# A change to a kernel

A Trainium2 kernel in Tile for eight cores. Each change is traced through the code before it is run; then its result is given, and at the end why.

## The inputs

From the reference program:

~~~python
kernel_name = 'mk_adj_resnorm_d1_adj_r2_83be5f'
_drawn_inputs = setup_float32
def setup_float32(seed: int=0):
    np.random.seed(seed)
    _w = jnp.asarray
    def _rec_inputs():
        import jax
        import jax.numpy as jnp
        _gk = jax.random.key(0)
        x = -0.0005207 + 1.001 * jax.random.normal(jax.random.fold_in(_gk, 1), (4096, 256), jnp.float32)
        _a = jax.random.bernoulli(jax.random.fold_in(_gk, 2), 0.000488281, (4096, 4096))
        _af = _a.astype(jnp.float32)
        adj = _af
        return (x, adj)
    x, adj = _rec_inputs()
    def _L0_gnn_setup():
        import jax, jax.numpy as jnp
        import numpy as np
        N = 2048
        INPUT_DIM = 256
        KEY_DIM = 64
        OUT_DIM = 256
        N_HEADS = 8
        def _xavier_normal(key, shape, gain):
            fan_in, fan_out = (shape[-2], shape[-1])
            std = gain * (2.0 / (fan_in + fan_out)) ** 0.5
            return jax.random.normal(key, shape, dtype=jnp.float32) * std
        key = jax.random.key(0)
        kx, ka, kk, kq, kv, ko = jax.random.split(key, 6)
        gain = 2.0 ** 0.5
        node_matrix = jax.random.normal(kx, (N, INPUT_DIM), dtype=jnp.float32)
        adjacency_matrix = jax.random.randint(ka, (N, N), 0, 2).astype(jnp.float32)
        Wks = _xavier_normal(kk, (N_HEADS, INPUT_DIM, KEY_DIM), gain)
        Wqs = _xavier_normal(kq, (N_HEADS, INPUT_DIM, KEY_DIM), gain)
        Wvs = _xavier_normal(kv, (N_HEADS, INPUT_DIM, KEY_DIM), gain)
        Wo = _xavier_normal(ko, (N_HEADS, KEY_DIM, OUT_DIM), gain)
        return {'node_matrix': node_matrix, 'adjacency_matrix': adjacency_matrix, 'Wks': Wks, 'Wqs': Wqs, 'Wvs': Wvs, 'Wo': Wo}
    _L0_gnn_all = _L0_gnn_setup()
    _L0_gnn_in = {k: v for k, v in _L0_gnn_all.items() if k in ('Wks', 'Wqs', 'Wvs', 'Wo')}
    del _L0_gnn_all
    return {'x': x, 'adj': adj, 'L0_gnn_Wks': _L0_gnn_in['Wks'], 'L0_gnn_Wqs': _L0_gnn_in['Wqs'], 'L0_gnn_Wvs': _L0_gnn_in['Wvs'], 'L0_gnn_Wo': _L0_gnn_in['Wo']}
def setup_float32(seed=0):
    import zlib
    import numpy as np
    out = dict(_drawn_inputs(seed))
    spreads = {}
    factors = {}
    for name, (base, spread) in spreads.items():
        noise = np.random.default_rng([zlib.crc32(name.encode()), seed]).standard_normal(out[name].shape)
        drawn = base * np.exp(spread * noise) if base else spread * noise
        out[name] = jnp.asarray(drawn.astype(out[name].dtype))
    for name, factor in factors.items():
        out[name] = (out[name] * factor).astype(out[name].dtype)
    return out
def setup_inputs():
    return {k: jnp.asarray(v).astype(jnp.bfloat16) for k, v in setup_float32(0).items()}
~~~

## The kernel

This version passes the check below.

~~~python
import numpy as np
import concourse.bass as bass
import concourse.tile as tile
from concourse import mybir
from concourse.libnrt import PhysicalAddress, get_dma_mask_from_physical, logical_to_physical_core_id
F32 = mybir.dt.float32
BF = mybir.dt.bfloat16
F16 = mybir.dt.float16
I32 = mybir.dt.int32
U32 = mybir.dt.uint32
A = mybir.AluOpType
ACTF = mybir.ActivationFunctionType
AX = mybir.AxisListType
N = 4096
D = 256
H = 8
KD = 64
HK = 512
R = 512
T = 4
E = 336
EC = 3
EW = EC * 128
NB = 16
W = 256
G = 4
S = 16
NSM = 24
RAW0 = (127 + 8) * 256
EPS = 1e-5
def input_shard_spec():
    return {"adj": (("core_a", "core_b", "hbm"), None)}
CB_EYE, CB_TRI, CB_BLK, CB_II, CB_IO, CB_F16, CB_F32, CB_N = 0, 128, 256, 288, 416, 672, 672 + 352, 672 + 352 + 8
def _consts(nc):
    import ml_dtypes
    bf = ml_dtypes.bfloat16
    cb = np.zeros((128, CB_N), dtype=bf)
    eye = np.eye(128, dtype=np.float32)
    cb[:, CB_EYE:CB_EYE + 128] = eye.astype(bf)
    cb[:, CB_TRI:CB_TRI + 128] = np.triu(np.ones((128, 128), np.float32), 1).astype(bf)
    blk = np.zeros((128, 4, H), np.float32)
    for c in range(4):
        for p in range(128):
            blk[p, c, (c * 128 + p) // KD] = 1.0
    cb[:, CB_BLK:CB_BLK + 32] = blk.reshape(128, 32).astype(bf)
    cb[:, CB_II:CB_II + 128] = np.arange(1, 129).astype(bf)
    cb[:, CB_IO:CB_IO + W] = np.arange(W).astype(bf)
    f16 = np.zeros((128, E + S), np.float16)
    f16[:, :E] = np.arange(E)
    f16[:, E:E + S] = np.arange(S)
    cb[:, CB_F16:CB_F16 + E + S] = f16.view(bf)
    f32 = np.zeros((128, 4), np.float32)
    for c in range(EC):
        f32[:, c] = c * 128 + np.arange(128)
    f32[:, 3] = np.arange(128) + 1
    cb[:, CB_F32:CB_F32 + 8] = f32.view(bf)
    sr = np.zeros((8, 128, T), np.float32)
    for r in range(8):
        for t in range(T):
            sr[r, :, t] = RAW0 + r * R + t * 128 + np.arange(128)
    return nc.inline_tensor(cb, name="kc_cb"), nc.inline_tensor(sr, name="kc_sr")
def kernel(tc, ins, outs):
    nc = tc.nc
    x, adj = ins["x"], ins["adj"]
    wk, wq, wv, wo = (ins["L0_gnn_" + n] for n in ("Wks", "Wqs", "Wvs", "Wo"))
    out = outs[0]
    cd, srd = _consts(nc)
    pid = nc.partition_id()
    P = 128
    V = nc.vector
    from contextlib import ExitStack
    with ExitStack() as es:
        es.enter_context(nc.allow_low_precision(reason="small integers are exact"))
        cp = es.enter_context(tc.tile_pool(name="cp", bufs=1))
        eb = es.enter_context(tc.tile_pool(name="eb", bufs=4))
        sb = es.enter_context(tc.tile_pool(name="sb", bufs=2))
        psm = es.enter_context(tc.psum_pool(name="psm", bufs=3))
        psb = es.enter_context(tc.psum_pool(name="psb", bufs=2))
        ps1 = es.enter_context(tc.psum_pool(name="ps1", bufs=1))
        cb = cp.tile([P, CB_N], BF, name="cb")
        selfr = cp.tile([P, T], F32, name="selfr")
        xo = cp.tile([P, T, D], BF, name="xo")
        adjs = cp.tile([P, T, N], BF, name="adjs")
        wks = cp.tile([P, H, 2, KD], BF, name="wks")
        wqs = cp.tile([P, H, 2, KD], BF, name="wqs")
        wvs = cp.tile([P, H, 2, KD], BF, name="wvs")
        wos = cp.tile([P, 4, D], BF, name="wos")
        land = cp.tile([P, T, 8, D], BF, name="land")
        yn = cp.tile([P, T, D], BF, name="yn")
        epst = cp.tile([P, 1], F32, name="epst")
        def load_adj(t):
            for hf in range(2):
                nc.sync.dma_start(adjs[:, t, hf * 2048:(hf + 1) * 2048],
                                  adj[t * 128:(t + 1) * 128, hf * 2048:(hf + 1) * 2048])
        def load_w(wt, wd):
            nc.sync.dma_start(wt[:], wd[:, :, :].rearrange("h (p c) k -> p h c k", c=2))
        nc.sync.dma_start(cb[:], cd[:, :])
        load_adj(0)
        load_adj(1)
        nc.sync.dma_start(xo[:], x[bass.ds(pid * R, R), :].rearrange("(t p) d -> p t d", p=128))
        nc.sync.dma_start(selfr[:], srd[bass.ds(pid, 1), :, :].rearrange("o p t -> (o p) t"))
        load_adj(2)
        load_w(wqs, wq)
        load_w(wks, wk)
        load_adj(3)
        load_w(wvs, wv)
        for c in range(4):
            nc.sync.dma_start(wos[:, c, :], wo[:, 16 * c:16 * (c + 1), :].rearrange("h k o -> k h o"))
        ident = cb[:, CB_EYE:CB_EYE + 128]
        tri2 = cb[:, CB_TRI:CB_TRI + 128]
        blk = cb[:, CB_BLK:CB_BLK + 32].rearrange("p (c h) -> p c h", c=4)
        iota_i = cb[:, CB_II:CB_II + 128]
        iota_w = cb[0:1, CB_IO:CB_IO + W]
        iota_e2 = cb[:, CB_F16:CB_F16 + E].bitcast(F16)
        iota_s2 = cb[:, CB_F16 + E:CB_F16 + E + S].bitcast(F16)
        cf2 = cb[:, CB_F32:CB_F32 + 6].bitcast(F32)
        pidx = cb[:, CB_F32 + 6:CB_F32 + 8].bitcast(F32)
        V.memset(epst[:], EPS)
        ones1 = cp.tile([1, 128], BF, name="ones1")
        V.memset(ones1[:], 1.0)
        pkw = cp.tile([P, NB, 128], BF, name="pkw")
        for b in range(NB):
            V.tensor_scalar(pkw[:, b, :], ident, float(2.0 ** b * W), None, A.mult)
        nc.scalar.preload_act_table_set("natural_log_exp_and_others")
        st_ = [dict() for _ in range(T)]
        words = cp.tile([P, T, G * 8], F32, name="words")
        res3 = cp.tile([P, T, 2, G * 8], I32, name="res3")
        deg = cp.tile([P, T], BF, name="deg")
        scnt = cp.tile([P, T], F32, name="scnt")
        mj_all = cp.tile([P, T, EC, S + 1], F32, name="mj_all")
        nc.gpsimd.memset(mj_all[:], 2048.0)
        r16_all = cp.tile([P, T, S + 2], F16, name="r16_all")
        w3_all = cp.tile([P, T, 32], F32, name="w3_all")
        zmax = cp.tile([P, T], F32, name="zmax")
        oh_all = cp.tile([P, T, EW], BF, name="oh_all")
        nc.gpsimd.memset(oh_all[:, :, E:EW], 0.0)
        xd_all = cp.tile([P, 2, 2, EW], BF, name="xd_all")
        nc.gpsimd.memset(xd_all[:, :, :, E:EW], 0.0)
        pr_all = cp.tile([P, 2, 4, EW], BF, name="pr_all")
        nc.gpsimd.memset(pr_all[:, :, :, E:EW], 0.0)
        def ext(t):
            s = st_[t]
            pk = ps1.tile([P, W], F32, name="pk", tag="pk")
            nc.tensor.matmul(pk[:], ones1[:], iota_w, start=True, stop=False)
            for b in range(NB):
                nc.tensor.matmul(pk[:], pkw[:, b, :], adjs[:, t, b * W:(b + 1) * W], start=False, stop=(b == NB - 1))
            wd = words[:, t]
            for g in range(G):
                V.max(wd[:, g * 8:(g + 1) * 8], pk[:, g * 64:(g + 1) * 64])
            hh = eb.tile([P, 3, 32], I32, name="hh")
            w1 = eb.tile([P, 32], F32, name="w1")
            w2 = eb.tile([P, 32], F32, name="w2")
            wi = eb.tile([P, 32], I32, name="wi")
            nn = eb.tile([P, 32], I32, name="nn")
            V.tensor_single_scalar(hh[:, 0, :], wd.bitcast(I32), 0x7F800000, A.bitwise_and)
            V.tensor_copy(wi[:], wd)
            V.tensor_tensor(w1[:], wd, hh[:, 0, :].bitcast(F32), A.subtract)
            V.tensor_single_scalar(nn[:], wi[:], 255, A.bitwise_and)
            V.tensor_single_scalar(hh[:, 1, :], w1[:].bitcast(I32), 0x7F800000, A.bitwise_and)
            V.tensor_tensor(w2[:], w1[:], hh[:, 1, :].bitcast(F32), A.subtract)
            V.tensor_single_scalar(hh[:, 2, :], w2[:].bitcast(I32), 0x7F800000, A.bitwise_and)
            V.tensor_tensor(w3_all[:, t, :], w2[:], hh[:, 2, :].bitcast(F32), A.subtract)
            jr = eb.tile([P, 3, 32], I32, name="jr")
            V.scalar_tensor_tensor(jr[:], hh[:], 15, nn[:].unsqueeze(1).to_broadcast([P, 3, 32]),
                                   A.logical_shift_right, A.bitwise_or)
            js = eb.tile([P, S], F32, name="js")
            jf = jr[:].rearrange("p l s -> p (l s)")
            V.max(js[:, 0:8], jf)
            jj2 = eb.tile([P, 96], F32, name="jj2")
            V.match_replace(jj2[:], js[:, 0:8], jf, 0.0)
            V.max(js[:, 8:16], jj2[:])
            vd = eb.tile([P, S], F32, name="vd")
            V.tensor_scalar(vd[:], js[:], float(RAW0) - 0.5, None, A.is_gt, A.add, accum_out=deg[:, t:t + 1])
            r16 = r16_all[:, t]
            V.tensor_scalar(r16[:, 0:S], js[:], float(RAW0 + 2048), None, A.subtract)
            pe = ps1.tile([P, 64], F32, name="pe", tag="sme")
            nc.tensor.matmul(pe[:, 60:61], tri2, deg[:, t:t + 1], start=True, stop=True)
            ab = eb.tile([P, E], mybir.dt.int16, name="ab")
            V.tensor_scalar(ab[:], iota_e2, pe[:, 60:61], None, A.subtract)
            V.tensor_copy(r16[:, S:S + 1], pe[:, 60:61])
            oh = oh_all[:, t]
            V.tensor_scalar(oh[:, 0:E], ab[:].bitcast(mybir.dt.uint16), deg[:, t:t + 1], None, A.is_lt)
            pa = pe[:, 0:EC * (S + 2)].rearrange("p (c s) -> p c s", c=EC)
            for c in range(EC):
                nc.tensor.matmul(pa[:, c, :], oh[:, c * 128:(c + 1) * 128], r16, start=True, stop=True)
            rank = eb.tile([P, EC], F32, name="rank")
            V.tensor_tensor(rank[:], cf2, pa[:, :, S], A.subtract)
            ms = eb.tile([P, EC, S], F32, name="ms")
            V.tensor_tensor(ms[:], iota_s2.unsqueeze(1).to_broadcast([P, EC, S]),
                            rank[:].unsqueeze(2).to_broadcast([P, EC, S]), A.is_equal)
            V.tensor_tensor(mj_all[:, t, :, 0:S], ms[:], pa[:, :, 0:S], A.mult)
            ji = eb.tile([P, EC], I32, name="ji")
            V.tensor_reduce(ji[:], mj_all[:, t], AX.X, A.add)
            rowe = eb.tile([P, EC], F32, name="rowe")
            V.tensor_copy(rowe[:], pa[:, :, S + 1])
            xe = eb.tile([P, EC, D], BF, name="xe")
            for c in range(EC):
                nc.gpsimd.indirect_dma_start(
                    out=xe[:, c, :], out_offset=None, in_=x[:, :],
                    in_offset=bass.IndirectOffsetOnAxis(ap=ji[:, c:c + 1], axis=0))
            oht = eb.tile([P, EC, 128], BF, name="oht")
            for c in range(EC):
                V.tensor_scalar(oht[:, c, :], iota_i, rowe[:, c:c + 1], None, A.is_equal)
            sc = eb.tile([P, S], F32, name="sc")
            V.tensor_scalar(sc[:], js[:], selfr[:, t:t + 1], None, A.is_equal, A.add, accum_out=scnt[:, t:t + 1])
            s.update(oh=oh, xe=xe, oht=oht)
        for t in range(T):
            V.tensor_copy(r16_all[:, t, S + 1:S + 2], pidx)
        for t in range(T):
            ext(t)
        wkr = cp.tile([P, 2, HK], BF, name="wkr")
        for c in range(2):
            V.tensor_copy(wkr[:, c, :].rearrange("p (h k) -> p h k", h=H), wks[:, :, c, :])
        wvr = cp.tile([P, 2, HK], BF, name="wvr")
        for c in range(2):
            V.tensor_copy(wvr[:, c, :].rearrange("p (k h) -> p h k", h=H), wvs[:, :, c, :])
        nxo = cp.tile([P, T, D], BF, name="nxo")
        V.tensor_scalar(nxo[:], xo[:], -1.0, None, A.mult)
        xT = cp.tile([P, 2, R], BF, name="xT")
        for t in range(T):
            pt = psm.tile([P, 2, 128], BF, name="pt", tag="mm")
            for c in range(2):
                nc.tensor.transpose(pt[:, c, :], xo[:, t, :].rearrange("p (d c) -> p c d", c=2)[:, c, :], ident)
            nc.scalar.copy(xT[:, :, t * 128:(t + 1) * 128], pt[:])
        Q = cp.tile([P, T, HK], BF, name="Q")
        for t in range(T):
            pq = psm.tile([P, HK], F32, name="pq", tag="mm")
            for c in range(2):
                nc.tensor.matmul(pq[:], xT[:, c, t * 128:(t + 1) * 128],
                                 wqs[:, :, c, :], start=(c == 0), stop=(c == 1))
            nc.scalar.copy(Q[:, t, :], pq[:])
        wvT = cp.tile([P, 4, 2, 128], BF, name="wvT")
        M = cp.tile([P, 2, D], BF, name="M")
        def own_m():
            for i in range(2):
                pt = psb.tile([P, 2, 2, 128], BF, name="ptw", tag="mb")
                for q in range(2):
                    for c in range(2):
                        nc.tensor.transpose(pt[:, q, c, :], wvr[:, c, (2 * i + q) * 128:(2 * i + q + 1) * 128], ident)
                nc.scalar.copy(wvT[:, 2 * i:2 * i + 2], pt[:])
            pm = psb.tile([P, 2, D], F32, name="pm", tag="mb")
            for c in range(2):
                for q in range(4):
                    nc.tensor.matmul(pm[:, c, :], wvT[:, q, c, :], wos[:, q, :], start=(q == 0), stop=(q == 3))
            nc.scalar.copy(M[:], pm[:])
        def main_a(t):
            s = st_[t]
            oh, xe, oht = s["oh"], s["xe"], s["oht"]
            xd = xd_all[:, t % 2]
            pr = pr_all[:, t % 2]
            qe = sb.tile([P, 4, E], BF, name="qe")
            ke = sb.tile([P, 4, E], BF, name="ke")
            for hc in range(4):
                pq = psm.tile([P, E], F32, name="pqe", tag="mm")
                nc.tensor.matmul(pq[:], Q[:, t, hc * 128:(hc + 1) * 128], oh[:, 0:E], start=True, stop=True)
                nc.scalar.copy(qe[:, hc, :], pq[:])
            for k in range(2):
                px = psm.tile([P, E], F32, name="px", tag="mm")
                nc.tensor.matmul(px[:], nxo[:, t, :].rearrange("p (d c) -> p c d", c=2)[:, k, :], oh[:, 0:E],
                                 start=True, stop=False)
                for c in range(EC):
                    w = min(128, E - c * 128)
                    nc.tensor.matmul(px[:, c * 128:c * 128 + w],
                                     xe[:, c, :].rearrange("p (d c) -> p c d", c=2)[:, k, :], ident[:, 0:w],
                                     start=False, stop=(c == EC - 1))
                nc.scalar.copy(xd[:, k, 0:E], px[:])
            for hc in range(4):
                pkd = psm.tile([P, E], F32, name="pkd", tag="mm")
                for c in range(2):
                    nc.tensor.matmul(pkd[:], wkr[:, c, hc * 128:(hc + 1) * 128], xd[:, c, 0:E], start=(c == 0), stop=(c == 1))
                nc.scalar.copy(ke[:, hc, :], pkd[:])
                if hc % 2 == 1:
                    V.tensor_tensor(pr[:, hc - 1:hc + 1, 0:E], ke[:, hc - 1:hc + 1, :], qe[:, hc - 1:hc + 1, :], A.mult)
            sm = ps1.tile([P, 64], F32, name="sm", tag="smm")
            pz = sm[:, 0:24].rearrange("p (c h) -> p c h", c=EC)
            pden = sm[:, 24:32]
            prd = sm[:, 32:56].rearrange("p (c h) -> p c h", c=EC)
            for c in range(EC):
                for hc in range(4):
                    nc.tensor.matmul(pz[:, c, :], pr[:, hc, c * 128:(c + 1) * 128], blk[:, hc, :],
                                     start=(hc == 0), stop=(hc == 3))
            V.tensor_reduce(zmax[:, t:t + 1], sm[:, 0:24], AX.X, A.max)
            pe8 = sb.tile([P, EC, H], BF, name="pe8")
            nc.scalar.activation(pe8[:], pz, ACTF.Exp, scale=0.125)
            for c in range(EC):
                nc.tensor.matmul(pden, oht[:, c, :], pe8[:, c, :], start=(c == 0), stop=(c == EC - 1))
            den = sb.tile([P, H], F32, name="den")
            V.tensor_scalar(den[:], pden, 1.0, scnt[:, t:t + 1], A.add, A.subtract)
            rden = sb.tile([P, H], BF, name="rden")
            V.reciprocal(rden[:], den[:])
            for c in range(EC):
                nc.tensor.matmul(prd[:, c, :], oh[:, c * 128:(c + 1) * 128], rden[:], start=True, stop=True)
            pn = sb.tile([P, EC, H], BF, name="pn")
            V.tensor_tensor(pn[:], pe8[:], prd, A.mult)
            s.update(pn=pn, xd=xd)
        def layernorm(py, dst):
            st = sb.tile([P, 6], F32, name="st")
            V.bn_stats(st[:], py[:])
            mv = sb.tile([P, 2], F32, name="mv")
            V.bn_aggr(mv[:], st[:])
            lv = sb.tile([P, 1], F32, name="lv")
            nc.scalar.activation(lv[:], mv[:, 1:2], ACTF.Ln, bias=epst[:, 0:1])
            rs = sb.tile([P, 1], F32, name="rs")
            nc.scalar.activation(rs[:], lv[:], ACTF.Exp, scale=-0.5)
            V.tensor_scalar(dst, py[:], mv[:, 0:1], rs[:, 0:1], A.subtract, A.mult)
        def main_b(t):
            s = st_[t]
            pn, xd, oht = s["pn"], s["xd"], s["oht"]
            ve = sb.tile([P, EC, KD, H], BF, name="ve")
            pw = sb.tile([P, EC, KD, H], BF, name="pw")
            for c in range(EC):
                pv = psb.tile([P, HK], F32, name="pve", tag="mb")
                for k in range(2):
                    nc.tensor.matmul(pv[:], xd[:, k, c * 128:(c + 1) * 128], wvr[:, k, :],
                                     start=(k == 0), stop=(k == 1))
                if c < 2:
                    nc.scalar.copy(ve[:, c].rearrange("p k h -> p (k h)"), pv[:])
                    if c == 1:
                        V.tensor_tensor(pw[:, 0:2], ve[:, 0:2], pn[:, 0:2, :].unsqueeze(2).to_broadcast([P, 2, KD, H]), A.mult)
                else:
                    V.tensor_tensor(pw[:, c], pv[:].rearrange("p (k h) -> p k h", h=H),
                                    pn[:, c, :].unsqueeze(1).to_broadcast([P, KD, H]), A.mult)
            pag = psb.tile([P, 4, 128], F32, name="pag", tag="mb")
            for hc in range(4):
                for c in range(EC):
                    nc.tensor.matmul(pag[:, hc, :], pw[:, c].rearrange("p k h -> p (k h)")[:, hc * 128:(hc + 1) * 128],
                                     oht[:, c, :], start=(c == 0), stop=(c == EC - 1))
            aT = sb.tile([P, 4, 128], BF, name="aT")
            nc.scalar.copy(aT[:], pag[:])
            py = psb.tile([P, D], F32, name="py", tag="mb")
            nc.tensor.matmul(py[:], ident, xo[:, t, :], start=True, stop=False)
            for c in range(2):
                nc.tensor.matmul(py[:], xT[:, c, t * 128:(t + 1) * 128], M[:, c, :], start=False, stop=False)
            for hc in range(4):
                nc.tensor.matmul(py[:], aT[:, hc, :], wos[:, hc, :], start=False, stop=(hc == 3))
            layernorm(py, yn[:, t, :])
        flag = cp.tile([P, 16], F32, name="flag")
        flags = cp.tile([P, 8, 16], F32, name="flags")
        fany = cp.tile([P, 1], I32, name="fany")
        ones2 = cp.tile([P, P], BF, name="ones2")
        nc.gpsimd.memset(ones2[:], 1.0)
        nc.gpsimd.memset(flag[:], 0.0)
        def checks():
            fc = cp.tile([P, 5], F32, name="fc")
            fj = cp.tile([P, T, 32], F32, name="fj")
            tot = cp.tile([P, T], F32, name="tot")
            V.tensor_scalar(fj[:, :, 0:G], words[:].rearrange("p t (g k) -> p t g k", k=8)[:, :, :, 7], W - 0.5, None,
                            A.is_gt, A.add, accum_out=fc[:, 0:1])
            V.tensor_scalar(fj[:], w3_all[:], W - 0.5, None, A.is_gt, A.add, accum_out=fc[:, 1:2])
            V.tensor_scalar(fj[:, :, 0], deg[:], S - 0.5, None, A.is_gt, A.add, accum_out=fc[:, 2:3])
            V.tensor_tensor(tot[:], r16_all[:, :, S], deg[:], A.add)
            V.tensor_scalar(fj[:, :, 0], tot[:], E + 0.5, None, A.is_gt, A.add, accum_out=fc[:, 3:4])
            V.tensor_scalar(fj[:, :, 0], zmax[:], 60.0 * 8.0, None, A.is_gt, A.add, accum_out=fc[:, 4:5])
            fr = cp.tile([P, 1], F32, name="fr")
            V.tensor_reduce(fr[:], fc[:], AX.X, A.add)
            fb = cp.tile([P, 1], BF, name="fb")
            V.tensor_scalar(fb[:], fr[:], 0.5, None, A.is_gt)
            pf = ps1.tile([P, 64], F32, name="pf", tag="sme")
            nc.tensor.matmul(pf[:, 0:1], ones2[:], fb[:], start=True, stop=True)
            V.tensor_copy(flag[:, 0:1], pf[:, 0:1])
        def dense(yd):
            with tc.tile_pool(name="dn", bufs=1) as dn, tc.tile_pool(name="dx", bufs=1) as dx:
                XT = dn.tile([P, 2, N], BF, name="XT")
                for i in range(8):
                    xc = dx.tile([P, 4, D], BF, name="xc")
                    nc.sync.dma_start(xc[:], x[i * 512:(i + 1) * 512, :].rearrange("(t p) d -> p t d", p=128))
                    for c in range(2):
                        pt = psm.tile([P, 4, 128], BF, name="dpt", tag="mm")
                        for j in range(4):
                            nc.tensor.transpose(pt[:, j, :], xc[:, j, :].rearrange("p (d c) -> p c d", c=2)[:, c, :], ident)
                        nc.scalar.copy(XT[:, c, i * 512:(i + 1) * 512], pt[:].rearrange("p j q -> p (j q)"))
                for t in range(T):
                    dg = adjs[:, t, bass.ds(pid * R + t * 128, 128)]
                    V.tensor_tensor(dg, dg, ident, A.max)
                    V.tensor_scalar(adjs[:, t, :], adjs[:, t, :], 1.0, 1e16, A.subtract, A.mult)
                KT = dn.tile([KD, N], BF, name="KT")
                QT = dn.tile([KD, R], BF, name="QT")
                VH = dn.tile([P, 32, KD], BF, name="VH")
                SS = dn.tile([P, N], F32, name="SS")
                PB = dn.tile([P, N], BF, name="PB")
                av = dn.tile([P, T, KD, H], BF, name="av")
                rmx = dn.tile([P, 1], F32, name="rmx")
                nmx = dn.tile([P, 1], F32, name="nmx")
                rsum = dn.tile([P, 1], F32, name="rsum")
                rrec = dn.tile([P, 1], F32, name="rrec")
                for h in range(H):
                    for i in range(8):
                        pk_ = psm.tile([P, 512], F32, name="dpk", tag="mm")
                        for c in range(2):
                            nc.tensor.matmul(pk_[0:KD, :], wks[:, h, c, :], XT[:, c, i * 512:(i + 1) * 512],
                                             start=(c == 0), stop=(c == 1))
                        nc.scalar.copy(KT[:, i * 512:(i + 1) * 512], pk_[0:KD, :])
                    pq_ = psm.tile([P, 512], F32, name="dpq", tag="mm")
                    for c in range(2):
                        nc.tensor.matmul(pq_[0:KD, :], wqs[:, h, c, :], xT[:, c, :], start=(c == 0), stop=(c == 1))
                    nc.scalar.copy(QT[:], pq_[0:KD, :])
                    for i in range(4):
                        pv_ = psb.tile([P, 8, KD], F32, name="dpv", tag="mb")
                        for j in range(8):
                            m = i * 8 + j
                            for c in range(2):
                                nc.tensor.matmul(pv_[:, j, :], XT[:, c, m * 128:(m + 1) * 128], wvs[:, h, c, :],
                                                 start=(c == 0), stop=(c == 1))
                        nc.scalar.copy(VH[:, i * 8:(i + 1) * 8, :], pv_[:])
                    with tc.For_i(0, T, 1) as ti:
                        for i in range(8):
                            ps_ = psm.tile([P, 512], F32, name="dps", tag="mm")
                            nc.tensor.matmul(ps_[:], QT[:, bass.ds(ti * 128, 128)], KT[:, i * 512:(i + 1) * 512],
                                             start=True, stop=True)
                            V.scalar_tensor_tensor(SS[:, i * 512:(i + 1) * 512], ps_[:], 0.125,
                                                   adjs[:, bass.ds(ti, 1), i * 512:(i + 1) * 512].rearrange("p o n -> p (o n)"),
                                                   A.mult, A.add)
                        V.tensor_reduce(rmx[:], SS[:], AX.X, A.max)
                        V.tensor_scalar(nmx[:], rmx[:], -1.0, None, A.mult)
                        nc.scalar.activation(PB[:], SS[:], ACTF.Exp, bias=nmx[:, 0:1], accum_out=rsum[:, 0:1])
                        V.reciprocal(rrec[:], rsum[:])
                        po = psb.tile([P, KD], F32, name="dpo", tag="mb")
                        for i in range(8):
                            pt = psm.tile([P, 4, 128], BF, name="dpp", tag="mm")
                            for j in range(4):
                                m = i * 4 + j
                                nc.tensor.transpose(pt[:, j, :], PB[:, m * 128:(m + 1) * 128], ident)
                            PT = dx.tile([P, 4, 128], BF, name="PT")
                            nc.scalar.copy(PT[:], pt[:])
                            for j in range(4):
                                m = i * 4 + j
                                nc.tensor.matmul(po[:], PT[:, j, :], VH[:, m, :], start=(m == 0), stop=(m == 31))
                        V.tensor_scalar(av[:, bass.ds(ti, 1), :, h].rearrange("p o k -> p (o k)"), po[:], rrec[:, 0:1], None, A.mult)
                for t in range(T):
                    pt = psm.tile([P, 4, 128], BF, name="dpa", tag="mm")
                    for c in range(4):
                        nc.tensor.transpose(pt[:, c, :], av[:, t].rearrange("p k h -> p (k h)")[:, c * 128:(c + 1) * 128], ident)
                    aT = dx.tile([P, 4, 128], BF, name="daT")
                    nc.scalar.copy(aT[:], pt[:])
                    py = psb.tile([P, D], F32, name="dpy", tag="mb")
                    nc.tensor.matmul(py[:], ident, xo[:, t, :], start=True, stop=False)
                    for hc in range(4):
                        nc.tensor.matmul(py[:], aT[:, hc, :], wos[:, hc, :], start=False, stop=(hc == 3))
                    layernorm(py, yd[:, t, :])
        land2 = nc.dram_tensor("land2", [T, 8, 128, D], BF)
        yd = cp.tile([P, T, D], BF, name="yd")
        outv = out[:, :].rearrange("(r t p) d -> t p r d", r=8, p=128)
        with tc.collective(replica_groups=[list(range(8))], sems=T + 2, shared_outs=[land[:], land2[:, :, :, :], flags[:]]) as cc:
            def send(src, dst, sem):
                for arm in tc.SwitchCoreId([mybir.EngineType.Pool], n=256):
                    r = arm.logical % 8
                    tgt = logical_to_physical_core_id(arm.logical - r, arm.node_id_4 & 1, trn_type="TRN2")
                    pa = PhysicalAddress.from_phys(tgt)
                    cc.remote_dma(dst(r), src, remote_sem=sem, pid=pa.pnc, routing_id=pa.rid,
                                  dma_engine_mask=get_dma_mask_from_physical(arm.pa.phys, tgt))
            main_a(0)
            own_m()
            for t in range(T):
                main_b(t)
                if t + 1 < T:
                    main_a(t + 1)
            checks()
            for t in range(T - 1):
                send(yn[:, t], lambda r: land[:, t, r], cc.sems[t])
            cc.remote_dma_broadcast_einops(flags[:], flag[:], remote_sem=cc.sems[T], repeat="R p f -> S p R f")
            send(yn[:, T - 1], lambda r: land[:, T - 1, r], cc.sems[T - 1])
            cc.wait_inc(cc.sems[T], 16, acquire=[flags[:]])
            V.tensor_reduce(fany[:], flags[:, :, 0], AX.X, A.add)
            with tc.If(pid == 0):
                for t in range(T):
                    cc.wait_inc(cc.sems[t], 96, acquire=[land[:, t]])
                    nc.sync.dma_start(outv[t], land[:, t])
            bad = nc.values_load(fany[0:1, 0:1], min_val=0, max_val=8 * 128)
            with tc.If(bad > 0):
                dense(yd)
                for t in range(T):
                    send(yd[:, t], lambda r: land2[t, r], cc.sems[T + 1])
                with tc.If(pid == 0):
                    cc.wait_inc(cc.sems[T + 1], 96 * T, acquire=[land2[:, :, :, :]])
                    for t in range(T):
                        nc.sync.dma_start(out[:, :].rearrange("(r t p) d -> t r p d", r=8, p=128)[t], land2[t])
~~~

## The check

Each version is built for the chip and then run in the instruction-level simulator with its race detector on. The run must end, and the outputs must be finite and agree with the reference within bounds. A version can fail by a data race, a semaphore race, a deadlock, NaN or inf, wrong values, a read of memory that it has not written, or a refusal by the build. The simulator fills memory that was never written with NaN and refuses most reads of bytes that still belong to an earlier tile. Tile gives a tile its slot at its first write; tiles of one tag take their slots in the order in which the code first writes them, while other ready work may be reordered; a deadlock over slots is found when the kernel is built.

## Change 1, to the kernel above

~~~diff
--- before.py
+++ after.py
@@ -89,23 +89,20 @@
         yn = cp.tile([P, T, D], BF, name="yn")
         epst = cp.tile([P, 1], F32, name="epst")
         def load_adj(t):
-            for hf in range(2):
-                nc.sync.dma_start(adjs[:, t, hf * 2048:(hf + 1) * 2048],
-                                  adj[t * 128:(t + 1) * 128, hf * 2048:(hf + 1) * 2048])
+            return [nc.sync.dma_start(adjs[:, t, hf * 2048:(hf + 1) * 2048],
+                                      adj[t * 128:(t + 1) * 128, hf * 2048:(hf + 1) * 2048]) for hf in range(2)]
         def load_w(wt, wd):
             nc.sync.dma_start(wt[:], wd[:, :, :].rearrange("h (p c) k -> p h c k", c=2))
         nc.sync.dma_start(cb[:], cd[:, :])
         load_adj(0)
-        load_adj(1)
         nc.sync.dma_start(xo[:], x[bass.ds(pid * R, R), :].rearrange("(t p) d -> p t d", p=128))
         nc.sync.dma_start(selfr[:], srd[bass.ds(pid, 1), :, :].rearrange("o p t -> (o p) t"))
-        load_adj(2)
         load_w(wqs, wq)
         load_w(wks, wk)
-        load_adj(3)
         load_w(wvs, wv)
         for c in range(4):
             nc.sync.dma_start(wos[:, c, :], wo[:, 16 * c:16 * (c + 1), :].rearrange("h k o -> k h o"))
+        load_adj(1)
         ident = cb[:, CB_EYE:CB_EYE + 128]
         tri2 = cb[:, CB_TRI:CB_TRI + 128]
         blk = cb[:, CB_BLK:CB_BLK + 32].rearrange("p (c h) -> p c h", c=4)
@@ -118,6 +115,11 @@
         V.memset(epst[:], EPS)
         ones1 = cp.tile([1, 128], BF, name="ones1")
         V.memset(ones1[:], 1.0)
+        wz = cp.tile([P, W], BF, name="wz")
+        V.memset(wz[:], 0.0)
+        pwu = ps1.tile([P, W], F32, name="pwu", tag="pk")
+        for i in range(16):
+            nc.tensor.matmul(pwu[:], wz[:, 0:128], wz[:], start=True, stop=True)
         pkw = cp.tile([P, NB, 128], BF, name="pkw")
         for b in range(NB):
             V.tensor_scalar(pkw[:, b, :], ident, float(2.0 ** b * W), None, A.mult)
@@ -131,7 +133,7 @@
         nc.gpsimd.memset(mj_all[:], 2048.0)
         r16_all = cp.tile([P, T, S + 2], F16, name="r16_all")
         w3_all = cp.tile([P, T, 32], F32, name="w3_all")
-        zmax = cp.tile([P, T], F32, name="zmax")
+        zmin = cp.tile([P, T], F32, name="zmin")
         oh_all = cp.tile([P, T, EW], BF, name="oh_all")
         nc.gpsimd.memset(oh_all[:, :, E:EW], 0.0)
         xd_all = cp.tile([P, 2, 2, EW], BF, name="xd_all")
@@ -165,16 +167,16 @@
                                    A.logical_shift_right, A.bitwise_or)
             js = eb.tile([P, S], F32, name="js")
             jf = jr[:].rearrange("p l s -> p (l s)")
+            vd = eb.tile([P, 96], F32, name="vd")
+            V.tensor_scalar(vd[:], jf, RAW0 - 0.5, None, A.is_gt, A.add, accum_out=deg[:, t:t + 1])
+            pe = ps1.tile([P, 64], F32, name="pe", tag="sme")
+            nc.tensor.matmul(pe[:, 60:61], tri2, deg[:, t:t + 1], start=True, stop=True)
             V.max(js[:, 0:8], jf)
             jj2 = eb.tile([P, 96], F32, name="jj2")
             V.match_replace(jj2[:], js[:, 0:8], jf, 0.0)
             V.max(js[:, 8:16], jj2[:])
-            vd = eb.tile([P, S], F32, name="vd")
-            V.tensor_scalar(vd[:], js[:], float(RAW0) - 0.5, None, A.is_gt, A.add, accum_out=deg[:, t:t + 1])
             r16 = r16_all[:, t]
             V.tensor_scalar(r16[:, 0:S], js[:], float(RAW0 + 2048), None, A.subtract)
-            pe = ps1.tile([P, 64], F32, name="pe", tag="sme")
-            nc.tensor.matmul(pe[:, 60:61], tri2, deg[:, t:t + 1], start=True, stop=True)
             ab = eb.tile([P, E], mybir.dt.int16, name="ab")
             V.tensor_scalar(ab[:], iota_e2, pe[:, 60:61], None, A.subtract)
             V.tensor_copy(r16[:, S:S + 1], pe[:, 60:61])
@@ -194,10 +196,11 @@
             rowe = eb.tile([P, EC], F32, name="rowe")
             V.tensor_copy(rowe[:], pa[:, :, S + 1])
             xe = eb.tile([P, EC, D], BF, name="xe")
-            for c in range(EC):
-                nc.gpsimd.indirect_dma_start(
+            s["gat"] = []
+            for c in range(EC):
+                s["gat"].append(nc.gpsimd.indirect_dma_start(
                     out=xe[:, c, :], out_offset=None, in_=x[:, :],
-                    in_offset=bass.IndirectOffsetOnAxis(ap=ji[:, c:c + 1], axis=0))
+                    in_offset=bass.IndirectOffsetOnAxis(ap=ji[:, c:c + 1], axis=0)))
             oht = eb.tile([P, EC, 128], BF, name="oht")
             for c in range(EC):
                 V.tensor_scalar(oht[:, c, :], iota_i, rowe[:, c:c + 1], None, A.is_equal)
@@ -206,16 +209,26 @@
             s.update(oh=oh, xe=xe, oht=oht)
         for t in range(T):
             V.tensor_copy(r16_all[:, t, S + 1:S + 2], pidx)
-        for t in range(T):
+        ext(0)
+        gate = cp.tile([1, 1], F32, name="gate")
+        gi = nc.gpsimd.memset(gate[:], 0.0)
+        for c in range(EC):
+            tc.add_manual_dep(gi.ins, st_[0]["gat"][c].ins.name,
+                              mybir.DependencyInfo(mybir.DependencyClass.NoSync, mybir.DependencyReason.DATA))
+        for t in (2, 3):
+            for ld in load_adj(t):
+                tc.add_manual_dep(ld.ins, gi.ins.name,
+                                  mybir.DependencyInfo(mybir.DependencyClass.Sync, mybir.DependencyReason.DATA))
+        for t in range(1, T):
             ext(t)
         wkr = cp.tile([P, 2, HK], BF, name="wkr")
         for c in range(2):
-            V.tensor_copy(wkr[:, c, :].rearrange("p (h k) -> p h k", h=H), wks[:, :, c, :])
+            nc.scalar.copy(wkr[:, c, :].rearrange("p (h k) -> p h k", h=H), wks[:, :, c, :])
         wvr = cp.tile([P, 2, HK], BF, name="wvr")
         for c in range(2):
-            V.tensor_copy(wvr[:, c, :].rearrange("p (k h) -> p h k", h=H), wvs[:, :, c, :])
-        nxo = cp.tile([P, T, D], BF, name="nxo")
-        V.tensor_scalar(nxo[:], xo[:], -1.0, None, A.mult)
+            nc.scalar.copy(wvr[:, c, :].rearrange("p (k h) -> p h k", h=H), wvs[:, :, c, :])
+        nid = cp.tile([P, 128], BF, name="nid")
+        V.tensor_scalar(nid[:], ident, -1.0, None, A.mult)
         xT = cp.tile([P, 2, R], BF, name="xT")
         for t in range(T):
             pt = psm.tile([P, 2, 128], BF, name="pt", tag="mm")
@@ -229,20 +242,6 @@
                 nc.tensor.matmul(pq[:], xT[:, c, t * 128:(t + 1) * 128],
                                  wqs[:, :, c, :], start=(c == 0), stop=(c == 1))
             nc.scalar.copy(Q[:, t, :], pq[:])
-        wvT = cp.tile([P, 4, 2, 128], BF, name="wvT")
-        M = cp.tile([P, 2, D], BF, name="M")
-        def own_m():
-            for i in range(2):
-                pt = psb.tile([P, 2, 2, 128], BF, name="ptw", tag="mb")
-                for q in range(2):
-                    for c in range(2):
-                        nc.tensor.transpose(pt[:, q, c, :], wvr[:, c, (2 * i + q) * 128:(2 * i + q + 1) * 128], ident)
-                nc.scalar.copy(wvT[:, 2 * i:2 * i + 2], pt[:])
-            pm = psb.tile([P, 2, D], F32, name="pm", tag="mb")
-            for c in range(2):
-                for q in range(4):
-                    nc.tensor.matmul(pm[:, c, :], wvT[:, q, c, :], wos[:, q, :], start=(q == 0), stop=(q == 3))
-            nc.scalar.copy(M[:], pm[:])
         def main_a(t):
             s = st_[t]
             oh, xe, oht = s["oh"], s["xe"], s["oht"]
@@ -256,12 +255,12 @@
                 nc.scalar.copy(qe[:, hc, :], pq[:])
             for k in range(2):
                 px = psm.tile([P, E], F32, name="px", tag="mm")
-                nc.tensor.matmul(px[:], nxo[:, t, :].rearrange("p (d c) -> p c d", c=2)[:, k, :], oh[:, 0:E],
+                nc.tensor.matmul(px[:], xo[:, t, :].rearrange("p (d c) -> p c d", c=2)[:, k, :], oh[:, 0:E],
                                  start=True, stop=False)
                 for c in range(EC):
                     w = min(128, E - c * 128)
                     nc.tensor.matmul(px[:, c * 128:c * 128 + w],
-                                     xe[:, c, :].rearrange("p (d c) -> p c d", c=2)[:, k, :], ident[:, 0:w],
+                                     xe[:, c, :].rearrange("p (d c) -> p c d", c=2)[:, k, :], nid[:, 0:w],
                                      start=False, stop=(c == EC - 1))
                 nc.scalar.copy(xd[:, k, 0:E], px[:])
             for hc in range(4):
@@ -279,9 +278,9 @@
                 for hc in range(4):
                     nc.tensor.matmul(pz[:, c, :], pr[:, hc, c * 128:(c + 1) * 128], blk[:, hc, :],
                                      start=(hc == 0), stop=(hc == 3))
-            V.tensor_reduce(zmax[:, t:t + 1], sm[:, 0:24], AX.X, A.max)
+            V.tensor_reduce(zmin[:, t:t + 1], sm[:, 0:24], AX.X, A.min)
             pe8 = sb.tile([P, EC, H], BF, name="pe8")
-            nc.scalar.activation(pe8[:], pz, ACTF.Exp, scale=0.125)
+            nc.scalar.activation(pe8[:], pz, ACTF.Exp, scale=-0.125)
             for c in range(EC):
                 nc.tensor.matmul(pden, oht[:, c, :], pe8[:, c, :], start=(c == 0), stop=(c == EC - 1))
             den = sb.tile([P, H], F32, name="den")
@@ -291,17 +290,15 @@
             for c in range(EC):
                 nc.tensor.matmul(prd[:, c, :], oh[:, c * 128:(c + 1) * 128], rden[:], start=True, stop=True)
             pn = sb.tile([P, EC, H], BF, name="pn")
-            V.tensor_tensor(pn[:], pe8[:], prd, A.mult)
+            V.scalar_tensor_tensor(pn[:], pe8[:], -1.0, prd, A.mult, A.mult)
             s.update(pn=pn, xd=xd)
         def layernorm(py, dst):
             st = sb.tile([P, 6], F32, name="st")
             V.bn_stats(st[:], py[:])
             mv = sb.tile([P, 2], F32, name="mv")
             V.bn_aggr(mv[:], st[:])
-            lv = sb.tile([P, 1], F32, name="lv")
-            nc.scalar.activation(lv[:], mv[:, 1:2], ACTF.Ln, bias=epst[:, 0:1])
             rs = sb.tile([P, 1], F32, name="rs")
-            nc.scalar.activation(rs[:], lv[:], ACTF.Exp, scale=-0.5)
+            nc.gpsimd.tensor_scalar(rs[:], mv[:, 1:2], EPS, -0.5, A.add, A.pow)
             V.tensor_scalar(dst, py[:], mv[:, 0:1], rs[:, 0:1], A.subtract, A.mult)
         def main_b(t):
             s = st_[t]
@@ -322,15 +319,16 @@
                                     pn[:, c, :].unsqueeze(1).to_broadcast([P, KD, H]), A.mult)
             pag = psb.tile([P, 4, 128], F32, name="pag", tag="mb")
             for hc in range(4):
+                for c in range(2):
+                    nc.tensor.matmul(pag[:, hc, :], wvr[:, c, hc * 128:(hc + 1) * 128],
+                                     xT[:, c, t * 128:(t + 1) * 128], start=(c == 0), stop=False)
                 for c in range(EC):
                     nc.tensor.matmul(pag[:, hc, :], pw[:, c].rearrange("p k h -> p (k h)")[:, hc * 128:(hc + 1) * 128],
-                                     oht[:, c, :], start=(c == 0), stop=(c == EC - 1))
+                                     oht[:, c, :], start=False, stop=(c == EC - 1))
             aT = sb.tile([P, 4, 128], BF, name="aT")
             nc.scalar.copy(aT[:], pag[:])
             py = psb.tile([P, D], F32, name="py", tag="mb")
             nc.tensor.matmul(py[:], ident, xo[:, t, :], start=True, stop=False)
-            for c in range(2):
-                nc.tensor.matmul(py[:], xT[:, c, t * 128:(t + 1) * 128], M[:, c, :], start=False, stop=False)
             for hc in range(4):
                 nc.tensor.matmul(py[:], aT[:, hc, :], wos[:, hc, :], start=False, stop=(hc == 3))
             layernorm(py, yn[:, t, :])
@@ -350,7 +348,7 @@
             V.tensor_scalar(fj[:, :, 0], deg[:], S - 0.5, None, A.is_gt, A.add, accum_out=fc[:, 2:3])
             V.tensor_tensor(tot[:], r16_all[:, :, S], deg[:], A.add)
             V.tensor_scalar(fj[:, :, 0], tot[:], E + 0.5, None, A.is_gt, A.add, accum_out=fc[:, 3:4])
-            V.tensor_scalar(fj[:, :, 0], zmax[:], 60.0 * 8.0, None, A.is_gt, A.add, accum_out=fc[:, 4:5])
+            V.tensor_scalar(fj[:, :, 0], zmin[:], -60.0 * 8.0, None, A.is_lt, A.add, accum_out=fc[:, 4:5])
             fr = cp.tile([P, 1], F32, name="fr")
             V.tensor_reduce(fr[:], fc[:], AX.X, A.add)
             fb = cp.tile([P, 1], BF, name="fb")
@@ -449,7 +447,6 @@
                     cc.remote_dma(dst(r), src, remote_sem=sem, pid=pa.pnc, routing_id=pa.rid,
                                   dma_engine_mask=get_dma_mask_from_physical(arm.pa.phys, tgt))
             main_a(0)
-            own_m()
             for t in range(T):
                 main_b(t)
                 if t + 1 < T:
~~~

### Trace

1. Hunks in order.
   - `load_adj` returns its two DMAs. `load_adj(1)` moves behind the weights, and 2 and 3 leave the prologue.
   - `wz` and `pwu` (tag "pk", `ps1`) are new, with 16 matmuls.
   - `zmax` becomes `zmin`.
   - In `ext`, `deg` is counted over `jf` (96 wide) and `pe` (tag "sme") is written earlier.
   - Gather handles go into `s["gat"]`.
   - `gate` and manual dependencies are added, and `load_adj(2)` and `load_adj(3)` follow `ext(0)`.
   - `wkr` and `wvr` copies move to ScalarE, and `nxo` gives way to `nid`.
   - `own_m`, `wvT` and `M` are removed.
   - Signs flip in `px`, the `Exp` scale, `pn` and the flag test.
   - `layernorm` uses a GpSimd pow.
   - `pag` gains eight matmuls, and `py` loses two.

2. Loads. Does anything read `adjs[:, 2]` or `adjs[:, 3]` before its load is traced? `ext(0)` reads only slice 0. `ext(1)` to `ext(3)` come after the `for t in (2, 3)` loop, and `load_adj(1)` stands before every `ext`. Tile tracks each later read against the writing DMA, so all four slices are written before use.

3. Warm-up. `V.memset(wz[:], 0.0)` writes all 128×256 bf16 values before the matmuls. Each matmul has lhsT [128,128] and rhs [128,256], giving 1 KiB per partition in one bank.
   - `pwu` and four `pk` tiles share one slot. `pwu` is first written before `pk(0)` in code order, and its last accessor is matmul 15, which needs only `wz`. The slot is therefore released without waiting on anything later.
   - `pk(0)` opens with `start=True`, which clears the bits `pwu` set. No value of `pwu` survives.
   - Banks: `psm` 3, `psb` 2, `ps1` three tags, total 8, as before.

4. Degree count. Does the wide count equal the old one? A word is the sum of 2^b·256 plus w. A found neighbour gives (135+b)·256 | w, at least 34560 = `RAW0`.
   - With no bit left the remainder is below 256, so its exponent is at most 134 and the value at most 134·256+255 = 34559, below `RAW0 - 0.5`. Neither form counts it.
   - `js` holds the 16 largest entries, so counts up to 16 agree. A larger count still trips `deg > S - 0.5`.
   - Values stay below 151·256 = 38656, exact in fp32. `vd` is [P,96] as `jf` is. The accumulator goes to bf16 `deg`, so the int32 accumulator restriction concerns neither output.
   - `pe[:, 60:61]` is written after `deg`. `pa` uses columns 0 to 53 of the same tile after `ab` and the `r16` copy have been traced, so the layout is unchanged.

5. Manual dependencies. Can they close a cycle? `gi` follows the three gathers of `ext(0)` on GpSimd. The four loads on SP follow `gi`. The gathers need `ji`, which comes from `ext(0)`, hence slice 0, `cb` and `pidx`. Nothing there needs slices 2 or 3.
   - On SP the gated DMAs come after all weight loads and `load_adj(1)` in code; the later SP work is output stores.
   - Read in the opposite direction, the edges make loads precede `gi` and `gi` precede gathers, which also has no data cycle.
   - `gate` is never read, so the NoSync class protects no bytes. The calls omit `reason=`; whether that has a default is not printed.

6. ScalarE copies. `wkr[:, c]` and `wvr[:, c]` for c = 0 and 1 cover both halves with the same views as before. ScalarE reads and writes SBUF, and bf16 is copied to bf16. The first readers are `pkd`, `pve` and now `pag`, all traced later.

7. Signs. `px` starts with `xo` through `oh`, then subtracts `xe` through `nid`, giving x_i − x_j where it was x_j − x_i.
   - `ke` and so `pz` are negated, and `scale=-0.125` restores the exponent. `den` is unchanged.
   - `ve` is negated, and `pn` carries −1.0, so `pw` equals the old product, including the c = 2 branch that reads `pv` directly.
   - An unused edge column has zero `oh`, so `qe` is zero and `prd` is zero. Columns 336 to 383 of `xd` and `pr` keep their memset zeros.
   - `scalar_tensor_tensor` reads `pe8` from SBUF and `prd` from PSUM, one PSUM input, which VectorE accepts.
   - The flag test `zmin < -480` mirrors `zmax > 480`, and `zmin[:, t]` is written for all four t before `checks()`.

8. Own term. The old `py` added x_i·Wv·Wo through `M`. Now `pag[:, hc]` receives `wvr` chunk hc transposed times `xT` columns of tile t, giving [128 kh, 128 rows], the layout of the `pw` product. `wos[:, hc]` is then applied to the sum.
   - The c split agrees: `wvs` loads "(p c)", and `xT` transposes "(d c)". `py` still opens with `start=True` on the residual and closes at hc = 3. The own term appears exactly once.

9. Accumulation order in `pag`. The tile is 4·128·4 = 2048 bytes, one bank. For hc = 0: own c=0 starts, own c=1, then three `pw` matmuls add. For hc = 1 the start clears the bits of the whole bank, after group 0 is complete; hc = 3 likewise.
   - Own matmuls are ready before `pw`. Could hc = 1's start be scheduled ahead of hc = 0's `pw` adds? The Trainium skill says such a clear would make the next add overwrite, silently.
   - Tile keeps two TensorE instructions on one bank in queue order. `pz` gives concrete evidence: its c = 1, hc = 0 start is ready once the first `pr` pair exists, before c = 0's hc = 2 operand, and that kernel gets right values. Only a reordering of same-tile writes would break this one.

10. `layernorm`. `mv[:, 1:2]` and `rs` are SBUF fp32 [P,1], so GpSimd touches no PSUM; `bn_stats` on VectorE still reads `py`. (var + EPS)^−0.5 equals the former exp(−0.5·ln). Whether GpSimd accepts pow is something the Trainium skill does not say; the operand form is an ordinary two-immediate `tensor_scalar`. Variance is non-negative, so the base is at least 1e-5 and no NaN arises.
    - Neighbours on Pool: the sends are traced after all four `main_b`, and `rs` depends only on local work. The wait from Pool to VectorE to Pool closes no ring across cores.

11. Removals and space. `own_m` carried no explicit wait. No reader of `M`, `wvT`, `nxo` or `zmax` is left; `dense` uses `wks`, `wqs`, `wvs`, `xT`, `adjs`. SBUF loses 5 KiB per partition from `wvT`, `M` and `nxo`, and gains under 2.5 KiB. Collective counts 16, 96 and 96·T are untouched.

12. Weighing. No printed line yields a race, a cycle or a wrong number. The riskiest new access is the early-ready `start=True` into the shared `pag` bank, closed by TensorE queue order on one tile. The remaining doubt lies in builder acceptance of GpSimd pow and the manual dependencies. The expectation is that the version passes.

Verdict before the run: it passes the check (chance of passing: 84 in 100).

### Result

The version was refused by the build.

~~~text
AssertionError: tensor_scalar on nc.gpsimd: op0=add and op1=pow must each be one of bypass, add, subtract, mult, max, min, is_equal, is_gt, is_ge, is_le, is_lt, the Pool engine's TENSOR_SCALAR op set (neuron-cc: NCC_IXCG966 "Instruction engine check failed (Pool)"; a bit-vector op pair is a Vector-engine-only form there, NCC_IBIR766). not_equal and the bit-vector ops run on nc.vector.tensor_scalar; divide, pow, mod and abs_max on neither engine's tensor_scalar
~~~

## Trying a fix

Step 10 left open whether GpSimd accepts pow, and the build answers it. The message names `tensor_scalar` on `nc.gpsimd` with op0=add and op1=pow; the only such line is `nc.gpsimd.tensor_scalar(rs[:], mv[:, 1:2], EPS, -0.5, A.add, A.pow)` in `layernorm`, which change 1 put in place of the `Ln` and `Exp` pair. Its op0 is in the listed set and its op1 is not. The message also excludes pow from the Vector engine's `tensor_scalar`, so moving the line to `V` is no cure. A repair must supply (var + EPS)^-0.5 without pow in a `tensor_scalar`. ScalarE gives exp(-0.5·ln(var + EPS)) from the set that is already preloaded, `natural_log_exp_and_others`. No other printed line uses `A.pow`, and both `main_b` and `dense` call this `layernorm`.

~~~diff
--- before.py
+++ after.py
@@ -298,6 +298,8 @@
             mv = sb.tile([P, 2], F32, name="mv")
             V.bn_aggr(mv[:], st[:])
+            lv = sb.tile([P, 1], F32, name="lv")
+            nc.scalar.activation(lv[:], mv[:, 1:2], ACTF.Ln, bias=epst[:, 0:1])
             rs = sb.tile([P, 1], F32, name="rs")
-            nc.gpsimd.tensor_scalar(rs[:], mv[:, 1:2], EPS, -0.5, A.add, A.pow)
+            nc.scalar.activation(rs[:], lv[:], ACTF.Exp, scale=-0.5)
             V.tensor_scalar(dst, py[:], mv[:, 0:1], rs[:, 0:1], A.subtract, A.mult)
         def main_b(t):
~~~

The refused operation is gone, and `epst` is still written before use. The two activations passed in the kernel before change 1. `lv` adds two small slots, well inside the space that `M`, `wvT` and `nxo` freed. The manual dependencies are traced before `layernorm`, so their calls were accepted, but their edges have not yet been scheduled. That and the early `start=True` writes into the bank of `pag` are what the refusal may still hide. Chance of passing: 82 in 100.

The patched version passed the check.

The run confirms that the build accepts `layernorm` without pow and that the rest of change 1, the manual dependencies and the eight added `pag` matmuls included, passes the check; the patched version was not run on a chip. The patch cures the fault for the check and adds no order beyond the data flow. It gives up one part of the change, the inverse root on GpSimd. No other place needs mending.

## Why change 1 failed

The deciding rule comes from the message: each op of a `tensor_scalar` has to be in the op set of its engine, whatever the operands' shapes and memories. The assertion fires as the instruction is built, first from `main_b(0)`. Before the change, the `Ln` and `Exp` activations gave the inverse root without any `tensor_scalar`.

On a chip. The build refuses this version, so no program exists and nothing reaches a chip.

The trace in hindsight. Step 10 went wrong. It raised whether GpSimd accepts pow, then wrote "the operand form is an ordinary two-immediate `tensor_scalar`" and went on to the variance and the Pool neighbours. An ordinary form was taken as a legal op. The question was the right one but stayed open, and step 12 carried it as "remaining doubt" while forecasting a pass.

The printed code gave a hint. The original kernel reached the inverse root by `Ln` and `Exp` on ScalarE, and its many `tensor_scalar` calls use mult, subtract, add and comparisons, never pow. The op list itself stands only in the message.

The other doubt in step 12, the manual dependencies without `reason=`, is closed by the patched version, which keeps them and passes. Step 5 is too narrow where it says that "the later SP work is output stores": `dense` also issues `nc.sync.dma_start(xc[:], ...)`, a load on SP. This does not touch the refusal.

To carry over. When a change adds a `tensor_scalar` or moves one to another engine, check each ALU op against the op set of the engine that it runs on, apart from operand shape and memory.
